# Extra window passes for edge tiles whose destinations span more than 128 nodes, with a run-time trip count computed in the setup phase

A Trainium2 kernel in raw Bass, reviewed for correctness before it was run.

## The reference

~~~python
import numpy as np
import jax
import jax.numpy as jnp
def _softmax(x, axis=-1):
    return jax.nn.softmax(x, axis=axis)
def _gelu(x):
    return jax.nn.gelu(x, approximate=True)
def _silu(x):
    return jax.nn.silu(x)
def _sigmoid(x):
    return jax.nn.sigmoid(x)
def _layernorm(x, axis=-1, eps=1e-05):
    m = jnp.mean(x, axis=axis, keepdims=True)
    v = jnp.var(x, axis=axis, keepdims=True)
    return (x - m) / jnp.sqrt(v + eps)
def _scatter_add(tgt, idx, src, axis=0):
    return tgt.at[idx].add(src)
def _segment_sum(src, seg, n):
    return jax.ops.segment_sum(src, seg, n)
kernel_name = 'mk_gnn_ffn_d1_gnn_r8_fc1e0b'
def setup_inputs(seed: int=0):
    np.random.seed(seed)
    _w = jnp.asarray
    def _rec_inputs():
        import jax
        import jax.numpy as jnp
        _gk = jax.random.key(seed)
        x = -0.0003713 + 1 * jax.random.normal(jax.random.fold_in(_gk, 1), (12500, 256), jnp.float32)
        src = jax.random.randint(jax.random.fold_in(_gk, 2), (200000,), 0, 12500, jnp.int32)
        dst = jnp.minimum((12500 * jax.random.uniform(jax.random.fold_in(_gk, 3), (200000,)) ** 2.0).astype(jnp.int32), 99999)
        _o = jnp.argsort(dst, stable=True)
        src = src[_o]
        dst = dst[_o]
        edge_weight = jax.random.uniform(jax.random.fold_in(_gk, 12), (200000,), jnp.float32, 0.0, 0.999998)
        return (x, src, dst, edge_weight)
    x, src, dst, edge_weight = _rec_inputs()
    def _L0_gnn_setup():
        import jax, jax.numpy as jnp
        import numpy as np
        EPS = 1e-05
        def _bn(x, gamma, beta):
            m = jnp.mean(x, axis=0)
            v = jnp.mean((x - m) ** 2, axis=0)
            return gamma * (x - m) * jax.lax.rsqrt(v + EPS) + beta
        def _hconv(x, src, dst, ew, w1, b1, w2, b2, g, b):
            h = jax.nn.relu(x @ w1 + b1)
            msg = ew[:, None] * h[src]
            agg = jax.ops.segment_sum(msg, dst, num_segments=x.shape[0])
            h = agg @ w2 + b2
            return jax.nn.relu(_bn(h, g, b))
        N, C, E = (6250, 256, 37500)
        key = jax.random.key(seed)
        ks = jax.random.split(key, 16)
        s = 1.0 / np.sqrt(C)
        inp = {'x': jax.random.normal(ks[0], (N, C), dtype=jnp.float32), 'hyperedge_index': jax.random.randint(ks[1], (2, E), 0, N, dtype=jnp.int32), 'hyperedge_weight': jax.random.uniform(ks[2], (E,), dtype=jnp.float32), 'c1_w1': jax.random.normal(ks[3], (C, C), dtype=jnp.float32) * s, 'c1_b1': jnp.zeros((C,), jnp.float32), 'c1_w2': jax.random.normal(ks[4], (C, C), dtype=jnp.float32) * s, 'c1_b2': jnp.zeros((C,), jnp.float32), 'c1_g': jnp.ones((C,), jnp.float32), 'c1_b': jnp.zeros((C,), jnp.float32), 'bn1_g': jnp.ones((C,), jnp.float32), 'bn1_b': jnp.zeros((C,), jnp.float32), 'c2_w1': jax.random.normal(ks[5], (C, C), dtype=jnp.float32) * s, 'c2_b1': jnp.zeros((C,), jnp.float32), 'c2_w2': jax.random.normal(ks[6], (C, C), dtype=jnp.float32) * s, 'c2_b2': jnp.zeros((C,), jnp.float32), 'c2_g': jnp.ones((C,), jnp.float32), 'c2_b': jnp.zeros((C,), jnp.float32), 'bn2_g': jnp.ones((C,), jnp.float32), 'bn2_b': jnp.zeros((C,), jnp.float32)}
        return inp
    _L0_gnn_all = _L0_gnn_setup()
    _L0_gnn_in = {k: v for k, v in _L0_gnn_all.items() if k in ('c1_w1', 'c1_b1', 'c1_w2', 'c1_b2', 'c1_g', 'c1_b', 'bn1_g', 'bn1_b', 'c2_w1', 'c2_b1', 'c2_w2', 'c2_b2', 'c2_g', 'c2_b', 'bn2_g', 'bn2_b')}
    del _L0_gnn_all
    def _L0_ffn_setup():
        import jax, jax.numpy as jnp
        import numpy as np
        BN_EPS = 0.001
        def _bn(h, g, b, m, v):
            return g * (h - m) * jax.lax.rsqrt(v + BN_EPS) + b
        key = jax.random.key(seed)
        ks = jax.random.split(key, 8)
        B, F, Df = (256, 64, 256)
        E, H, D = (8, 256, 256)
        s1 = 1.0 / np.sqrt(Df)
        s2 = 1.0 / np.sqrt(H)
        return {'x': jax.random.normal(ks[0], (B, F, Df), jnp.float32), 'Wr': jax.random.normal(ks[1], (Df, E), jnp.float32) * s1, 'br': jnp.zeros((E,), jnp.float32), 'W1': jax.random.normal(ks[2], (E, Df, H), jnp.float32) * s1, 'b1': jnp.zeros((E, H), jnp.float32), 'g1': jnp.ones((E, H), jnp.float32), 'be1': jnp.zeros((E, H), jnp.float32), 'm1': jnp.zeros((E, H), jnp.float32), 'v1': jnp.ones((E, H), jnp.float32), 'W2': jax.random.normal(ks[3], (E, H, H), jnp.float32) * s2, 'b2': jnp.zeros((E, H), jnp.float32), 'g2': jnp.ones((E, H), jnp.float32), 'be2': jnp.zeros((E, H), jnp.float32), 'm2': jnp.zeros((E, H), jnp.float32), 'v2': jnp.ones((E, H), jnp.float32), 'Wo': jax.random.normal(ks[4], (E, H, D), jnp.float32) * s2, 'bo': jnp.zeros((E, D), jnp.float32)}
    _L0_ffn_all = _L0_ffn_setup()
    _L0_ffn_in = {k: v for k, v in _L0_ffn_all.items() if k in ('Wr', 'br', 'W1', 'b1', 'g1', 'be1', 'm1', 'v1', 'W2', 'b2', 'g2', 'be2', 'm2', 'v2', 'Wo', 'bo')}
    del _L0_ffn_all
    return {'x': x, 'src': src, 'dst': dst, 'edge_weight': edge_weight, 'L0_gnn_c1_w1': _L0_gnn_in['c1_w1'], 'L0_gnn_c1_b1': _L0_gnn_in['c1_b1'], 'L0_gnn_c1_w2': _L0_gnn_in['c1_w2'], 'L0_gnn_c1_b2': _L0_gnn_in['c1_b2'], 'L0_gnn_c1_g': _L0_gnn_in['c1_g'], 'L0_gnn_c1_b': _L0_gnn_in['c1_b'], 'L0_gnn_bn1_g': _L0_gnn_in['bn1_g'], 'L0_gnn_bn1_b': _L0_gnn_in['bn1_b'], 'L0_gnn_c2_w1': _L0_gnn_in['c2_w1'], 'L0_gnn_c2_b1': _L0_gnn_in['c2_b1'], 'L0_gnn_c2_w2': _L0_gnn_in['c2_w2'], 'L0_gnn_c2_b2': _L0_gnn_in['c2_b2'], 'L0_gnn_c2_g': _L0_gnn_in['c2_g'], 'L0_gnn_c2_b': _L0_gnn_in['c2_b'], 'L0_gnn_bn2_g': _L0_gnn_in['bn2_g'], 'L0_gnn_bn2_b': _L0_gnn_in['bn2_b'], 'L0_ffn_Wr': _L0_ffn_in['Wr'], 'L0_ffn_br': _L0_ffn_in['br'], 'L0_ffn_W1': _L0_ffn_in['W1'], 'L0_ffn_b1': _L0_ffn_in['b1'], 'L0_ffn_g1': _L0_ffn_in['g1'], 'L0_ffn_be1': _L0_ffn_in['be1'], 'L0_ffn_m1': _L0_ffn_in['m1'], 'L0_ffn_v1': _L0_ffn_in['v1'], 'L0_ffn_W2': _L0_ffn_in['W2'], 'L0_ffn_b2': _L0_ffn_in['b2'], 'L0_ffn_g2': _L0_ffn_in['g2'], 'L0_ffn_be2': _L0_ffn_in['be2'], 'L0_ffn_m2': _L0_ffn_in['m2'], 'L0_ffn_v2': _L0_ffn_in['v2'], 'L0_ffn_Wo': _L0_ffn_in['Wo'], 'L0_ffn_bo': _L0_ffn_in['bo']}
def reference(x, src, dst, edge_weight, L0_gnn_c1_w1, L0_gnn_c1_b1, L0_gnn_c1_w2, L0_gnn_c1_b2, L0_gnn_c1_g, L0_gnn_c1_b, L0_gnn_bn1_g, L0_gnn_bn1_b, L0_gnn_c2_w1, L0_gnn_c2_b1, L0_gnn_c2_w2, L0_gnn_c2_b2, L0_gnn_c2_g, L0_gnn_c2_b, L0_gnn_bn2_g, L0_gnn_bn2_b, L0_ffn_Wr, L0_ffn_br, L0_ffn_W1, L0_ffn_b1, L0_ffn_g1, L0_ffn_be1, L0_ffn_m1, L0_ffn_v1, L0_ffn_W2, L0_ffn_b2, L0_ffn_g2, L0_ffn_be2, L0_ffn_m2, L0_ffn_v2, L0_ffn_Wo, L0_ffn_bo):
    import jax
    import jax.numpy as jnp
    def _L0_gnn_ref(x, hyperedge_index, hyperedge_weight, c1_w1, c1_b1, c1_w2, c1_b2, c1_g, c1_b, bn1_g, bn1_b, c2_w1, c2_b1, c2_w2, c2_b2, c2_g, c2_b, bn2_g, bn2_b):
        import jax, jax.numpy as jnp
        import numpy as np
        EPS = 1e-05
        def _bn(x, gamma, beta):
            m = jnp.mean(x, axis=0)
            v = jnp.mean((x - m) ** 2, axis=0)
            return gamma * (x - m) * jax.lax.rsqrt(v + EPS) + beta
        def _hconv(x, src, dst, ew, w1, b1, w2, b2, g, b):
            h = jax.nn.relu(x @ w1 + b1)
            msg = ew[:, None] * h[src]
            agg = jax.ops.segment_sum(msg, dst, num_segments=x.shape[0])
            h = agg @ w2 + b2
            return jax.nn.relu(_bn(h, g, b))
        src, dst = (hyperedge_index[0], hyperedge_index[1])
        residual = x
        h = _hconv(x, src, dst, hyperedge_weight, c1_w1, c1_b1, c1_w2, c1_b2, c1_g, c1_b)
        h = jax.nn.relu(_bn(h, bn1_g, bn1_b))
        h = _hconv(h, src, dst, hyperedge_weight, c2_w1, c2_b1, c2_w2, c2_b2, c2_g, c2_b)
        h = _bn(h, bn2_g, bn2_b)
        return jax.nn.relu(h + residual)
    def _L0_ffn_ref(x, Wr, br, W1, b1, g1, be1, m1, v1, W2, b2, g2, be2, m2, v2, Wo, bo):
        import jax, jax.numpy as jnp
        import numpy as np
        BN_EPS = 0.001
        def _bn(h, g, b, m, v):
            return g * (h - m) * jax.lax.rsqrt(v + BN_EPS) + b
        feat = jnp.mean(x, axis=0)
        w = jax.nn.softmax(feat @ Wr + br, axis=-1)
        h = jnp.einsum('bfd,edh->bfeh', x, W1) + b1
        h = jax.nn.relu(_bn(h, g1, be1, m1, v1))
        h = jnp.einsum('bfeh,ehk->bfek', h, W2) + b2
        h = jax.nn.relu(_bn(h, g2, be2, m2, v2))
        y = jnp.einsum('bfeh,ehd->bfed', h, Wo) + bo
        return jnp.einsum('bfed,fe->bfd', y, w)
    edge_index = jnp.stack([src, dst])
    x = x + _L0_gnn_ref(_layernorm(x, axis=-1), edge_index, edge_weight, L0_gnn_c1_w1, L0_gnn_c1_b1, L0_gnn_c1_w2, L0_gnn_c1_b2, L0_gnn_c1_g, L0_gnn_c1_b, L0_gnn_bn1_g, L0_gnn_bn1_b, L0_gnn_c2_w1, L0_gnn_c2_b1, L0_gnn_c2_w2, L0_gnn_c2_b2, L0_gnn_c2_g, L0_gnn_c2_b, L0_gnn_bn2_g, L0_gnn_bn2_b)
    x = x + _L0_ffn_ref(_layernorm(x, axis=-1)[None], L0_ffn_Wr, L0_ffn_br, L0_ffn_W1, L0_ffn_b1, L0_ffn_g1, L0_ffn_be1, L0_ffn_m1, L0_ffn_v1, L0_ffn_W2, L0_ffn_b2, L0_ffn_g2, L0_ffn_be2, L0_ffn_m2, L0_ffn_v2, L0_ffn_Wo, L0_ffn_bo)[0]
    return x
_drawn_inputs = setup_inputs
def setup_inputs(seed=0):
    import zlib
    import numpy as np
    out = dict(_drawn_inputs(seed))
    spreads = {'L0_gnn_c1_b1': (0.0, 0.1),
     'L0_gnn_c1_b2': (0.0, 0.8),
     'L0_gnn_c1_g': (1.0, 0.6),
     'L0_gnn_c1_b': (0.0, 0.1),
     'L0_gnn_bn1_g': (1.0, 0.2),
     'L0_gnn_bn1_b': (0.0, 0.1),
     'L0_gnn_c2_b1': (0.0, 0.1),
     'L0_gnn_c2_b2': (0.0, 0.8),
     'L0_gnn_c2_g': (1.0, 0.6),
     'L0_gnn_c2_b': (0.0, 0.1),
     'L0_gnn_bn2_g': (1.0, 0.2),
     'L0_gnn_bn2_b': (0.0, 0.1),
     'L0_ffn_br': (0.0, 0.416),
     'L0_ffn_b1': (0.0, 0.561),
     'L0_ffn_g1': (1.0, 0.544),
     'L0_ffn_be1': (0.0, 0.572),
     'L0_ffn_m1': (0.0, 0.559),
     'L0_ffn_v1': (1.0, 0.6),
     'L0_ffn_b2': (0.0, 0.4),
     'L0_ffn_g2': (1.0, 0.2),
     'L0_ffn_be2': (0.0, 0.42),
     'L0_ffn_m2': (0.0, 0.415),
     'L0_ffn_v2': (1.0, 0.6),
     'L0_ffn_bo': (0.0, 0.3)}
    factors = {}
    for name, (base, spread) in spreads.items():
        noise = np.random.default_rng([zlib.crc32(name.encode()), seed]).standard_normal(out[name].shape)
        drawn = base * np.exp(spread * noise) if base else spread * noise
        out[name] = jnp.asarray(drawn.astype(out[name].dtype))
    for name, factor in factors.items():
        out[name] = (out[name] * factor).astype(out[name].dtype)
    return out
~~~

## The kernel before

This version passed the check below.

~~~python
def build(nc, a, out):
    import numpy as np
    import concourse.bass as bass
    from concourse import mybir
    from contextlib import ExitStack
    fp32, f32r, i32 = mybir.dt.float32, mybir.dt.float32r, mybir.dt.int32
    ALU, ACT, AX = mybir.AluOpType, mybir.ActivationFunctionType, mybir.AxisListType
    P = 128
    N, C = a["x"].shape
    E = a["src"].shape[0]
    NX = a["L0_ffn_Wr"].shape[1]
    KC = C // P
    TPC = 4
    CH = TPC * P
    NCH = -(-N // CH)
    ET = -(-E // P)
    EB = -(-ET // P)
    LN_EPS, BN_EPS, FFN_EPS = 1e-5, 1e-5, 1e-3
    assert C == KC * P and N > P and E > P
    def nodes(c):
        return min(CH, N - c * CH)
    def tiles(c):
        return [(j, min(P, nodes(c) - j * P)) for j in range(-(-nodes(c) // P))]
    def groups(c):
        full, rest = divmod(nodes(c), P)
        return ([(0, full, P)] if full else []) + ([(full, 1, rest)] if rest else [])
    top = ExitStack()
    class Stream:
        def __init__(self, name, by=1):
            self.sem, self.n, self.by = top.enter_context(nc.semaphore(name)), 0, by
    streams = {}
    def stream(name, by=1):
        if name not in streams:
            streams[name] = Stream(name, by)
        return streams[name]
    queues = {e: [] for e in ("sync", "scalar", "vector", "gpsimd", "tensor")}
    waited = {}
    def step(engine, signal, waits, fn):
        need = {}
        for w in waits:
            if w is not None:
                need[w[0]] = max(need.get(w[0], 0), w[1])
        todo = [(s, v) for s, v in need.items() if waited.get((engine, s), 0) < v]
        for s, v in todo:
            waited[(engine, s)] = v
        token = None
        if signal is not None:
            signal.n += signal.by
            token = (signal, signal.n)
        def emit(eng):
            for s, v in todo:
                eng.wait_ge(s.sem, v)
            ins = fn(eng)
            if signal is not None:
                ins.then_inc(signal.sem, signal.by)
        queues[engine].append(emit)
        return token
    def run_block():
        with nc.Block() as block:
            for name in queues:
                def body(eng, todo=list(queues[name])):
                    for emit in todo:
                        emit(eng)
                getattr_free[name](block)(body)
                queues[name].clear()
    getattr_free = {
        "sync": lambda b: b.sync, "scalar": lambda b: b.scalar, "vector": lambda b: b.vector,
        "gpsimd": lambda b: b.gpsimd, "tensor": lambda b: b.tensor,
    }
    def dma(engine, name, waits, dst, src):
        return step(engine, stream(name, 16), waits, lambda g: g.dma_start(dst, src))
    def dve(name, waits, fn):
        return step("vector", stream(name), waits, fn)
    def act(name, waits, fn):
        return step("scalar", stream(name), waits, fn)
    def pool(name, waits, fn):
        return step("gpsimd", stream(name), waits, fn)
    def pe(name, waits, fns):
        def emit(g):
            for f in fns:
                ins = f(g)
            return ins
        return step("tensor", stream(name), waits, emit)
    def mm(o, l, r, start, stop):
        return lambda g: nc.tensor.matmul(o, l, r, start=start, stop=stop)
    def tr(o, i, ident_rows):
        return lambda g: nc.tensor.transpose(o, i, ident_rows)
    def rows_of(dram, c, buf, write):
        for j, k, r in groups(c):
            lo = c * CH + j * P
            d = dram[lo:lo + k * r, :].rearrange("(k p) n -> p k n", p=r)
            s = buf[0:r, j:j + k, :]
            yield (d, s) if write else (s, d)
    with top:
        def sb(ctx, name, shape, dt=fp32):
            return ctx.enter_context(nc.sbuf_tensor(name, shape, dt))
        def ps(ctx, name, shape):
            return ctx.enter_context(nc.psum_tensor(name, shape, fp32))
        h_dram = [nc.dram_tensor(f"h{i}", (N, C), fp32, kind="Internal").ap() for i in range(2)]
        x1_dram = nc.dram_tensor("x1", (N, C), fp32, kind="Internal").ap()
        base_dram = nc.dram_tensor("tile_base", (EB, P), i32, kind="Internal").ap()
        ident = sb(top, "ident", [P, P])
        eps_ln = sb(top, "eps_ln", [P, 1])
        eps_ffn = sb(top, "eps_ffn", [P, 1])
        ones_row = sb(top, "ones_row", [1, P])
        ln1 = sb(top, "ln1", [P, NCH * TPC, 2])
        conv_p = sb(top, "conv_p", [P, 10 * KC])
        ffn_p = [sb(top, f"ffn_p{i}", [P, 5 * NX * KC]) for i in range(2)]
        wr_raw = sb(top, "wr_raw", [P, KC, NX])
        br_all = sb(top, "br_all", [P, NX])
        bo_sb = sb(top, "bo_sb", [NX, C])
        conv_names = [f"L0_gnn_{n}" for c in "12" for n in (f"c{c}_b2", f"c{c}_g", f"c{c}_b", f"bn{c}_g", f"bn{c}_b")]
        def conv_col(layer, which, m):
            i = KC * (5 * layer + which) + m
            return conv_p[:, i:i + 1]
        def conv_cols(layer, which):
            i = KC * (5 * layer + which)
            return conv_p[:, i:i + KC]
        convs = ExitStack()
        w1 = [sb(convs, f"w1_{i}", [P, KC, C]) for i in range(2)]
        w2 = [sb(convs, f"w2_{i}", [P, KC, C]) for i in range(2)]
        b1_all = [sb(convs, f"b1_{i}", [P, C]) for i in range(2)]
        AW = N + P
        agg = sb(convs, "agg", [P, KC, AW])
        edges = ExitStack()
        src_col = sb(edges, "src_col", [P, EB * P], i32)
        rel_col = sb(edges, "rel_col", [P, EB * P])
        ew_col = sb(edges, "ew_col", [P, EB * P])
        base_row = sb(edges, "base_row", [1, EB * P], i32)
        lane = sb(edges, "lane", [P, P])
        with ExitStack() as s:
            raw = {n: sb(s, f"{n}_raw", [P, EB, P], dt) for n, dt in (("src", i32), ("dst", i32), ("ew", fp32))}
            src_f = sb(s, "src_f", [P, EB, P])
            dst_f = sb(s, "dst_f", [P, EB, P])
            tile_min = sb(s, "tile_min", [P, EB])
            base_i = sb(s, "base_i", [EB, P], i32)
            prow = [sb(s, f"prow{i}", [P, P]) for i in range(3)]
            brow = sb(s, "brow", [1, 2 * C + NX])
            pt = [ps(s, f"pt{i}", [P, 512]) for i in range(4)]
            zi = pool("init", [], lambda g: g.memset(ident[:, :], 0.0))
            ident_ready = pool("init", [zi], lambda g: g.affine_select(
                out=ident[:, :], in_=ident[:, :], compare_op=ALU.not_equal, fill=1.0, base=0,
                pattern=[[-1, P]], channel_multiplier=1))
            pool("init", [], lambda g: g.memset(eps_ln[:, :], LN_EPS))
            pool("init", [], lambda g: g.memset(eps_ffn[:, :], FFN_EPS))
            ones_ready = pool("init", [], lambda g: g.memset(ones_row[:, :], 1.0))
            pool("init", [], lambda g: g.iota(lane[:, :], pattern=[[1, P]], base=0, channel_multiplier=0,
                                              allow_small_or_imprecise_dtypes=True))
            agg_zero = pool("init", [], lambda g: g.memset(agg[:, :, :], 0.0))
            clear = [dve("clear", [], lambda g, r=r: g.memset(r[:, EB - 1, :], 0)) for r in raw.values()]
            loaded = {}
            full_blocks, last_tiles, last_edges = ET // P, (E - (ET // P) * P * P) // P, E % P
            for n, dram in (("src", a["src"]), ("dst", a["dst"]), ("ew", a["edge_weight"])):
                lo = full_blocks * P * P
                t = [dma("sync", f"ld_{n}", [], raw[n][:, 0:full_blocks, :],
                         dram[0:lo].rearrange("(b p e) -> p b e", p=P, e=P))]
                if last_tiles:
                    t.append(dma("sync", f"ld_{n}", [clear[-1]], raw[n][0:last_tiles, EB - 1, :],
                                 dram[lo:lo + last_tiles * P].rearrange("(p e) -> p e", e=P)))
                if last_edges:
                    lo += last_tiles * P
                    tail = dram[lo:E].rearrange("(p e) -> p e", p=1)
                    t.append(dma("sync", f"ld_{n}", [clear[-1]],
                                 raw[n][last_tiles:last_tiles + 1, EB - 1, 0:last_edges], tail))
                    if n == "dst":
                        need = P - last_edges
                        t.append(dma("sync", f"ld_{n}", [],
                                     raw[n][last_tiles:last_tiles + 1, EB - 1, last_edges:P],
                                     dram[E - need:E].rearrange("(p e) -> p e", p=1)))
                loaded[n] = t[-1]
            t = None
            for layer in range(2):
                for w, n in ((w1, "w1"), (w2, "w2")):
                    dma("scalar", "ld_w", [], w[layer][:, :, :],
                        a[f"L0_gnn_c{layer + 1}_{n}"].rearrange("(k p) n -> p k n", p=P))
                t = dma("scalar", "ld_par", [], brow[0:1, layer * C:(layer + 1) * C],
                        a[f"L0_gnn_c{layer + 1}_b1"].rearrange("(p n) -> p n", p=1))
            dma("scalar", "ld_par", [], brow[0:1, 2 * C:2 * C + NX], a["L0_ffn_br"].rearrange("(p n) -> p n", p=1))
            dma("scalar", "ld_par", [], bo_sb[:, :], a["L0_ffn_bo"])
            dma("scalar", "ld_par", [], wr_raw[:, :, :], a["L0_ffn_Wr"].rearrange("(k p) n -> p k n", p=P))
            for i, n in enumerate(conv_names):
                dma("scalar", "ld_par", [], prow[2][KC * i:KC * (i + 1), :], a[n].rearrange("(m p) -> m p", p=P))
            for layer in range(2):
                for i, n in enumerate(("g", "b", "be", "m", "v")):
                    w = NX * KC
                    params = dma("scalar", "ld_par", [], prow[layer][w * i:w * (i + 1), :],
                                 a[f"L0_ffn_{n}{layer + 1}"].rearrange("e (m p) -> (e m) p", p=P))
            weights_loaded = (stream("ld_w"), stream("ld_w").n)
            pars = []
            for i, (dst, w) in enumerate(((ffn_p[0], 5 * NX * KC), (ffn_p[1], 5 * NX * KC), (conv_p, 10 * KC))):
                turned = pe("p_par", [params, ident_ready], [tr(pt[i][:, 0:w], prow[i][0:w, :], ident[0:w, 0:w])])
                pars.append(dve("v_par", [turned], lambda g, dst=dst, i=i, w=w: g.tensor_copy(dst[:, :], pt[i][:, 0:w])))
            for i, (dst, lo, w) in enumerate(((b1_all[0], 0, C), (b1_all[1], C, C), (br_all, 2 * C, NX))):
                spread = pe("p_par", [ones_ready, pars[i]],
                            [mm(pt[i][:, 0:w], ones_row[:, :], brow[0:1, lo:lo + w], True, True)])
                par_done = dve("v_par", [spread], lambda g, dst=dst, i=i, w=w: g.tensor_copy(dst[:, :], pt[i][:, 0:w]))
            c_src = dve("v_idx", [loaded["src"], clear[-1]], lambda g: g.tensor_copy(src_f[:, :, :], raw["src"][:, :, :]))
            c_dst = dve("v_idx", [loaded["dst"], clear[-1]], lambda g: g.tensor_copy(dst_f[:, :, :], raw["dst"][:, :, :]))
            t_min = dve("v_idx", [c_dst], lambda g: g.tensor_reduce(tile_min[:, :], dst_f[:, :, :], AX.X, ALU.min))
            for b in range(EB):
                rel = dve("v_idx", [t_min], lambda g, b=b: g.tensor_scalar(
                    dst_f[:, b, :], dst_f[:, b, :], tile_min[:, b:b + 1], None, ALU.subtract))
            tb = pe("p_idx", [t_min, ident_ready, par_done], [tr(pt[3][0:EB, 0:P], tile_min[:, :], ident[:, :])])
            base_ready = dve("v_idx", [tb], lambda g: g.tensor_copy(base_i[:, :], pt[3][0:EB, 0:P]))
            stored = dma("sync", "st_base", [base_ready], base_dram, base_i[:, :])
            base_loaded = dma("sync", "ld_base", [stored], base_row[:, :],
                              base_dram.rearrange("(o b) p -> o (b p)", o=1))
            freed = [par_done, par_done, par_done, base_ready]
            n = 0
            for srcbuf, dstbuf, ready in ((src_f, src_col, c_src), (raw["ew"], ew_col, loaded["ew"]), (dst_f, rel_col, rel)):
                for b in range(0, EB, 4):
                    k = min(4, EB - b)
                    q = n % 4
                    turned = pe("p_idx", [ready, freed[q]],
                                [tr(pt[q][:, i * P:(i + 1) * P], srcbuf[:, b + i, :], ident[:, :]) for i in range(k)])
                    f = lambda g, dstbuf=dstbuf, b=b, k=k, q=q: g.tensor_copy(
                        dstbuf[:, b * P:(b + k) * P], pt[q][:, 0:k * P])
                    freed[q] = dve("v_idx", [turned], f)
                    n += 1
            dve("seen", [base_loaded, weights_loaded, params], lambda g: g.memset(base_i[0:1, 0:1], 0))
            run_block()
        def row_stats(tag, c, x, stats, mv, waits):
            for j, r in tiles(c):
                t = dve(f"{tag}_st", waits, lambda g, j=j, r=r: g.bn_stats(stats[0:r, j, :], x[0:r, j, :]))
            for j, r in tiles(c):
                t2 = dve(f"{tag}_ag", [t], lambda g, j=j, r=r: g.bn_aggr(mv[0:r, j, :], stats[0:r, j, :]))
            for j, k, r in groups(c):
                t3 = act(f"{tag}_sd", [t2], lambda g, j=j, k=k, r=r: g.activation(
                    mv[0:r, j:j + k, 1], mv[0:r, j:j + k, 1], ACT.Sqrt, bias=eps_ln[0:r, :]))
            for j, k, r in groups(c):
                t4 = dve(f"{tag}_rs", [t3], lambda g, j=j, k=k, r=r: g.reciprocal(
                    mv[0:r, j:j + k, 1], mv[0:r, j:j + k, 1]))
            return t4
        def normalize(tag, c, dst, x, mv, waits):
            for j, r in tiles(c):
                t = dve(f"{tag}_nm", waits, lambda g, j=j, r=r: g.tensor_scalar(
                    dst[0:r, j, :], x[0:r, j, :], mv[0:r, j, 0:1], mv[0:r, j, 1:2], ALU.subtract, ALU.mult))
            return t
        def hidden_rows(tag, c, colsT, w, bias, hbuf, pH, h_out, col_ready, pH_free, hbuf_free):
            prod = pe(f"{tag}_h", [col_ready, pH_free],
                      [mm(pH[0:r, j, :], colsT[:, k, j * P:j * P + r], w[:, k, :], k == 0, k == KC - 1)
                       for j, r in tiles(c) for k in range(KC)])
            for j, k, r in groups(c):
                biased = dve(f"{tag}_hb", [prod, hbuf_free], lambda g, j=j, k=k, r=r: g.tensor_tensor(
                    hbuf[0:r, j:j + k, :], pH[0:r, j:j + k, :],
                    bias[0:r, :].unsqueeze(1).broadcast_to([r, k, C]), ALU.add))
            for j, k, r in groups(c):
                relu = act(f"{tag}_hr", [biased], lambda g, j=j, k=k, r=r: g.activation(
                    hbuf[0:r, j:j + k, :], hbuf[0:r, j:j + k, :], ACT.Relu))
            for d, sbuf in rows_of(h_out, c, hbuf, True):
                st = dma("sync", f"{tag}_hst{c % 2}", [relu], d, sbuf)
            return prod, biased, st
        with ExitStack() as s:
            X = [sb(s, f"a_x{i}", [P, TPC, C]) for i in range(2)]
            Y = [sb(s, f"a_y{i}", [P, TPC, C]) for i in range(2)]
            YT = [sb(s, f"a_yt{i}", [P, KC, CH]) for i in range(2)]
            H = [sb(s, f"a_h{i}", [P, TPC, C]) for i in range(2)]
            ST = [sb(s, f"a_st{i}", [P, TPC, 6]) for i in range(2)]
            pT = [ps(s, f"a_pt{i}", [P, KC, CH]) for i in range(2)]
            pH = [ps(s, f"a_ph{i}", [P, TPC, C]) for i in range(2)]
            normed, turned, evac, prod, biased, hst = {}, {}, {}, {}, {}, {}
            front, back = [], []
            for c in range(NCH + 1):
                if c < NCH:
                    b = c % 2
                    mv = ln1[:, c * TPC:(c + 1) * TPC, :]
                    for d, sbuf in rows_of(a["x"], c, X[b], False):
                        ld = dma("sync", f"a_ld{b}", [normed.get(c - 2)], d, sbuf)
                    rs = row_stats("a", c, X[b], ST[b], mv, [ld])
                    normed[c] = normalize("a", c, Y[b], X[b], mv, [rs, turned.get(c - 2)])
                    turned[c] = pe("a_t", [normed[c], evac.get(c - 2)],
                                   [tr(pT[b][:, k, j * P:j * P + r], Y[b][0:r, j, k * P:(k + 1) * P], ident[0:r, 0:r])
                                    for j, r in tiles(c) for k in range(KC)])
                    nn = nodes(c)
                    evac[c] = act("a_ev", [turned[c], prod.get(c - 2)], lambda g, b=b, nn=nn: g.activation(
                        YT[b][:, :, 0:nn], pT[b][:, :, 0:nn], ACT.Copy))
                if c >= 1:
                    q = c - 1
                    prod[q], biased[q], hst[q] = hidden_rows(
                        "a", q, YT[q % 2], w1[0], b1_all[0], H[q % 2], pH[q % 2], h_dram[0],
                        evac[q], biased.get(q - 2), hst.get(q - 2))
            step("sync", stream("fence"), [hst[NCH - 1], hst[NCH - 2]], lambda g: g.nop())
            run_block()
        def aggregate(layer):
            R, RO, RP = 10, 4, 4
            with ExitStack() as s:
                G = [sb(s, f"g{layer}_{i}", [P, C]) for i in range(R)]
                OH = [sb(s, f"oh{layer}_{i}", [P, P]) for i in range(RO)]
                pA = [ps(s, f"pa{layer}_{i}", [P, 512]) for i in range(RP)]
                sums, onehot, added = {}, {}, {}
                t = f"g{layer}"
                LAG = 2
                regs = {}
                BATCH = 16
                def load_bases(g, e):
                    if not regs:
                        regs["r"] = [g.alloc_register(f"{t}_base{i}") for i in range(BATCH)]
                    k = min(BATCH, ET - e)
                    return g.load(regs["r"][0:k], base_row[0:1, e:e + k])
                for e in range(ET + LAG):
                    if e < ET:
                        gathered = step("gpsimd", stream(f"{t}_ga{e % R}", 16), [sums.get(e - R)],
                                        lambda g, e=e: g.indirect_dma_start(
                                            G[e % R][:, :], None, h_dram[layer],
                                            bass.IndirectOffsetOnAxis(ap=src_col[:, e:e + 1], axis=0)))
                        onehot[e] = dve(f"{t}_oh", [sums.get(e - RO)], lambda g, e=e: g.tensor_scalar(
                            OH[e % RO][:, :], lane[:, :], rel_col[:, e:e + 1], ew_col[:, e:e + 1],
                            ALU.is_equal, ALU.mult))
                        sums[e] = pe(f"{t}_mm", [gathered, onehot[e], added.get(e - RP)],
                                     [mm(pA[e % RP][:, k * P:(k + 1) * P], G[e % R][:, k * P:(k + 1) * P],
                                         OH[e % RO][:, :], True, True) for k in range(KC)])
                    if e >= LAG:
                        q = e - LAG
                        def add(g, q=q):
                            if q % BATCH == 0:
                                load_bases(g, q)
                            base = g.snap(regs["r"][q % BATCH], min_val=0, max_val=N - 1)
                            win = agg[:, :, bass.ds(base, P)]
                            return g.tensor_tensor(win, win, pA[q % RP][:, 0:KC * P].rearrange(
                                "p (k n) -> p k n", k=KC), ALU.add)
                        added[q] = dve(f"{t}_add", [sums[q], added.get(q - 1)], add)
                run_block()
        def norm_terms(tag, layer, which, stats, scale, shift, waits):
            mv = tag_mv[tag]
            for m in range(KC):
                t = dve("bn_ag", waits, lambda g, m=m: g.bn_aggr(
                    mv[:, m, :], stats[:, m, :, :].rearrange("p c s -> p (c s)")))
            t = act("bn_sd", [t], lambda g: g.activation(mv[:, :, 1], mv[:, :, 1], ACT.Sqrt, bias=eps_ln[:, :]))
            t = dve("bn_tm", [t], lambda g: g.reciprocal(mv[:, :, 1], mv[:, :, 1]))
            t = dve("bn_tm", [t], lambda g: g.tensor_tensor(scale[:, :], mv[:, :, 1], conv_cols(layer, which), ALU.mult))
            t = dve("bn_tm", [t], lambda g: g.tensor_tensor(mv[:, :, 0], mv[:, :, 0], scale[:, :], ALU.mult))
            return dve("bn_tm", [t], lambda g: g.tensor_tensor(shift[:, :], conv_cols(layer, which + 1), mv[:, :, 0], ALU.subtract))
        tag_mv = {}
        def conv_tail(layer, s, sc2, sh2):
            t = f"c{layer}"
            pZ = [ps(s, f"{t}_pz{i}", [P, KC, CH]) for i in range(2)]
            stats = [sb(s, f"{t}_st{i}", [P, KC, NCH, 6]) for i in range(2)]
            for i in range(2):
                tag_mv[f"{t}{i}"] = sb(s, f"{t}_mv{i}", [P, KC, 2])
            sc1, sh1 = sb(s, f"{t}_sc1", [P, KC]), sb(s, f"{t}_sh1", [P, KC])
            ev, st = {}, None
            for c in range(NCH):
                nn, lo = nodes(c), c * CH
                prod = pe(f"{t}_z", [ev.get(c - 2)],
                          [mm(pZ[c % 2][:, m, 0:nn], w2[layer][:, k, m * P:(m + 1) * P], agg[:, k, lo:lo + nn],
                              k == 0, k == KC - 1) for m in range(KC) for k in range(KC)])
                for m in range(KC):
                    ev[c] = act(f"{t}_ze", [prod], lambda g, m=m, nn=nn, lo=lo, c=c: g.activation(
                        agg[:, m, lo:lo + nn], pZ[c % 2][:, m, 0:nn], ACT.Identity, bias=conv_col(layer, 0, m)))
                for m in range(KC):
                    st = dve(f"{t}_zs", [ev[c]], lambda g, m=m, nn=nn, lo=lo, c=c: g.bn_stats(
                        stats[0][:, m, c, :], agg[:, m, lo:lo + nn]))
            terms = norm_terms(f"{t}0", layer, 1, stats[0], sc1, sh1, [st])
            for c in range(NCH):
                nn, lo = nodes(c), c * CH
                for m in range(KC):
                    u = act(f"{t}_u", [terms], lambda g, m=m, nn=nn, lo=lo: g.activation(
                        agg[:, m, lo:lo + nn], agg[:, m, lo:lo + nn], ACT.Relu, bias=sh1[:, m:m + 1],
                        scale=sc1[:, m:m + 1]))
                    st = dve(f"{t}_us", [u], lambda g, m=m, nn=nn, lo=lo, c=c: g.bn_stats(
                        stats[1][:, m, c, :], agg[:, m, lo:lo + nn]))
            return norm_terms(f"{t}1", layer, 3, stats[1], sc2, sh2, [st])
        aggregate(0)
        with ExitStack() as s:
            sc2, sh2 = sb(s, "b_sc2", [P, KC]), sb(s, "b_sh2", [P, KC])
            VT = [sb(s, f"b_v{i}", [P, KC, CH]) for i in range(2)]
            H = [sb(s, f"b_h{i}", [P, TPC, C]) for i in range(2)]
            pH = [ps(s, f"b_ph{i}", [P, TPC, C]) for i in range(2)]
            terms = conv_tail(0, s, sc2, sh2)
            prod, biased, hst, vt = {}, {}, {}, {}
            for c in range(NCH + 1):
                if c < NCH:
                    nn, lo, b = nodes(c), c * CH, c % 2
                    for m in range(KC):
                        vt[c] = act("b_v", [terms, prod.get(c - 2)], lambda g, m=m, nn=nn, lo=lo, b=b: g.activation(
                            VT[b][:, m, 0:nn], agg[:, m, lo:lo + nn], ACT.Relu, bias=sh2[:, m:m + 1],
                            scale=sc2[:, m:m + 1]))
                    pool("b_clr", [vt[c]], lambda g, lo=lo, nn=nn, c=c: g.memset(
                        agg[:, :, lo:(lo + nn if c < NCH - 1 else AW)], 0.0))
                if c >= 1:
                    q = c - 1
                    prod[q], biased[q], hst[q] = hidden_rows(
                        "b", q, VT[q % 2], w1[1], b1_all[1], H[q % 2], pH[q % 2], h_dram[1],
                        vt[q], biased.get(q - 2), hst.get(q - 2))
            step("sync", stream("fence"), [hst[NCH - 1], hst[NCH - 2]], lambda g: g.nop())
            run_block()
        aggregate(1)
        edges.close()
        with ExitStack() as s:
            sc2, sh2 = sb(s, "d_sc2", [P, KC]), sb(s, "d_sh2", [P, KC])
            QT = [sb(s, f"d_q{i}", [P, KC, CH]) for i in range(2)]
            X = [sb(s, f"d_x{i}", [P, TPC, C]) for i in range(2)]
            Y = [sb(s, f"d_y{i}", [P, TPC, C]) for i in range(2)]
            pR = [ps(s, f"d_pr{i}", [P, TPC, C]) for i in range(2)]
            terms = conv_tail(1, s, sc2, sh2)
            turned, summed, stored = {}, {}, {}
            for c in range(NCH):
                nn, lo, b = nodes(c), c * CH, c % 2
                mv = ln1[:, c * TPC:(c + 1) * TPC, :]
                for d, sbuf in rows_of(a["x"], c, X[b], False):
                    ld = dma("sync", f"d_ld{b}", [summed.get(c - 2)], d, sbuf)
                for m in range(KC):
                    q = act("d_q", [terms, turned.get(c - 2)], lambda g, m=m, nn=nn, lo=lo, b=b: g.activation(
                        QT[b][:, m, 0:nn], agg[:, m, lo:lo + nn], ACT.Identity, bias=sh2[:, m:m + 1],
                        scale=sc2[:, m:m + 1]))
                turned[c] = pe("d_t", [q, summed.get(c - 2)],
                               [tr(pR[b][0:r, j, k * P:(k + 1) * P], QT[b][:, k, j * P:j * P + r], ident[:, :])
                                for j, r in tiles(c) for k in range(KC)])
                nm = normalize("d", c, Y[b], X[b], mv, [ld, stored.get(c - 2)])
                for j, k, r in groups(c):
                    a1 = dve("d_a", [nm, turned[c]], lambda g, j=j, k=k, r=r, b=b: g.tensor_tensor(
                        Y[b][0:r, j:j + k, :], pR[b][0:r, j:j + k, :], Y[b][0:r, j:j + k, :], ALU.add))
                for j, k, r in groups(c):
                    summed[c] = dve("d_s", [a1], lambda g, j=j, k=k, r=r, b=b: g.scalar_tensor_tensor(
                        Y[b][0:r, j:j + k, :], Y[b][0:r, j:j + k, :], 0.0, X[b][0:r, j:j + k, :], ALU.max, ALU.add))
                for d, sbuf in rows_of(x1_dram, c, Y[b], True):
                    stored[c] = dma("scalar", f"d_st{b}", [summed[c]], d, sbuf)
            step("sync", stream("fence"), [stored[NCH - 1], stored[NCH - 2]], lambda g: g.nop())
            run_block()
        convs.close()
        with ExitStack() as s:
            names = ("W1", "W2", "Wo")
            whi = {n: sb(s, f"{n}_hi", [P, NX, KC, C], f32r) for n in names}
            wlo = {n: sb(s, f"{n}_lo", [P, NX, KC, C], f32r) for n in names}
            wst = [sb(s, f"wst{i}", [P, KC, C]) for i in range(2)]
            wrh, wrl = sb(s, "wrh", [P, KC, NX], f32r), sb(s, "wrl", [P, KC, NX], f32r)
            scale = [sb(s, f"f_sc{i}", [P, NX * KC]) for i in range(2)]
            shift = [sb(s, f"f_sh{i}", [P, NX * KC]) for i in range(2)]
            x1 = [sb(s, f"f_x{i}", [P, TPC, C]) for i in range(2)]
            y = sb(s, "f_y", [P, TPC, C])
            yhi = [sb(s, f"f_yh{i}", [P, KC, CH], f32r) for i in range(2)]
            ylo = [sb(s, f"f_yl{i}", [P, KC, CH], f32r) for i in range(2)]
            hf = [sb(s, f"f_hf{i}", [P, KC, CH]) for i in range(2)]
            hhi = [[sb(s, f"f_hh{l}{i}", [P, KC, CH], f32r) for i in range(2)] for l in range(2)]
            hlo = [[sb(s, f"f_hl{l}{i}", [P, KC, CH], f32r) for i in range(2)] for l in range(2)]
            ST = sb(s, "f_st", [P, TPC, 6])
            MV = sb(s, "f_mv", [P, TPC, 2])
            lg = sb(s, "f_lg", [P, TPC, NX])
            ex = sb(s, "f_ex", [P, TPC, NX])
            mx = sb(s, "f_mx", [P, TPC])
            sm = sb(s, "f_sm", [P, TPC])
            gate = [sb(s, f"f_gate{i}", [P, TPC, NX]) for i in range(2)]
            gT = sb(s, "f_gt", [NX, CH])
            p1 = ps(s, "f_p1", [P, KC, CH])
            p2 = ps(s, "f_p2", [P, KC, CH])
            p3 = ps(s, "f_p3", [P, TPC, C])
            pm = ps(s, "f_pm", [P, KC * CH])
            for l in range(2):
                w = NX * KC
                g_, b_, be_, m_, v_ = (ffn_p[l][:, i * w:(i + 1) * w] for i in range(5))
                t = act("f_sd", [], lambda g, v_=v_: g.activation(v_, v_, ACT.Sqrt, bias=eps_ffn[:, :]))
                t = dve("f_tm", [t], lambda g, v_=v_: g.reciprocal(v_, v_))
                t = dve("f_tm", [t], lambda g, v_=v_, g_=g_, l=l: g.tensor_tensor(scale[l][:, :], v_, g_, ALU.mult))
                t1 = dve("f_tm", [], lambda g, b_=b_, m_=m_: g.tensor_tensor(b_, b_, m_, ALU.subtract))
                t = dve("f_tm", [t1], lambda g, b_=b_, l=l: g.tensor_tensor(b_, b_, scale[l][:, :], ALU.mult))
                terms = dve("f_tm", [t], lambda g, b_=b_, be_=be_, l=l: g.tensor_tensor(shift[l][:, :], b_, be_, ALU.add))
            t = act("f_wr", [], lambda g: g.activation(wrh[:, :, :], wr_raw[:, :, :], ACT.Copy))
            wr_ready = dve("f_wl", [t], lambda g: g.tensor_tensor(
                wrl[:, :, :], wr_raw[:, :, :], wrh[:, :, :].bitcast(fp32), ALU.subtract))
            w_ready, w_n = {}, 0
            w_split = {}
            def split_weight(n, e):
                i = len(w_ready)
                b = i % 2
                ld = dma("sync", f"f_wld{b}", [w_split.get(i - 2)], wst[b][:, :, :],
                         a[f"L0_ffn_{n}"][e].rearrange("(k p) n -> p k n", p=P))
                hi = act("f_wh", [ld], lambda g: g.activation(whi[n][:, e, :, :], wst[b][:, :, :], ACT.Copy))
                w_split[i] = w_ready[n, e] = dve("f_wl", [hi], lambda g: g.tensor_tensor(
                    wlo[n][:, e, :, :], wst[b][:, :, :], whi[n][:, e, :, :].bitcast(fp32), ALU.subtract))
            NS = NCH * NX
            y_ready, gate_ready, acc_ready = {}, {}, {}
            l1, l2, l3, h1_ready, h2_ready, p1_free, p2_free, acc, stored = ({} for _ in range(9))
            pend = {}
            def load_x1(c):
                for d, sbuf in rows_of(x1_dram, c, x1[c % 2], False):
                    pend["x1", c] = dma("sync", f"f_ld{c % 2}", [stored.get(c - 2)], d, sbuf)
            def pre_norm(c):
                rs = row_stats("f", c, x1[c % 2], ST, MV, [pend["x1", c], pend.get(("y", c - 1))])
                pend["y", c] = normalize("f", c, y, x1[c % 2], MV, [rs, pend.get(("yt", c - 1))])
            def pre_turn(c):
                b, nn = c % 2, nodes(c)
                pend["yt", c] = t = pe("f_yt", [pend["y", c], pend.get(("pm", c - 1))],
                                       [tr(pm[:, k * CH + j * P:k * CH + j * P + r], y[0:r, j, k * P:(k + 1) * P],
                                           ident[0:r, 0:r]) for j, r in tiles(c) for k in range(KC)])
                v = pm[:, :].rearrange("p (k n) -> p k n", k=KC)[:, :, 0:nn]
                h = act("f_yh", [t, l1.get(c * NX - NX - 1)], lambda g: g.activation(yhi[b][:, :, 0:nn], v, ACT.Copy))
                y_ready[c] = dve("f_yl", [h], lambda g: g.tensor_tensor(
                    ylo[b][:, :, 0:nn], v, yhi[b][:, :, 0:nn].bitcast(fp32), ALU.subtract))
            def pre_gate(c):
                b = c % 2
                lgp = pm[:, 0:TPC * NX].rearrange("p (j e) -> p j e", e=NX)
                prods = [(yhi[b], wrh), (yhi[b], wrl), (ylo[b], wrh)]
                t = pe("f_lg", [y_ready[c], wr_ready],
                       [mm(lgp[0:r, j, :], u[:, k, j * P:j * P + r], w[:, k, :], i == 0 and k == 0, i == 2 and k == KC - 1)
                        for j, r in tiles(c) for i, (u, w) in enumerate(prods) for k in range(KC)])
                for j, k, r in groups(c):
                    t1 = dve("f_g", [t, pend.get(("ex", c - 1))], lambda g, j=j, k=k, r=r: g.tensor_tensor(
                        lg[0:r, j:j + k, :], lgp[0:r, j:j + k, :],
                        br_all[0:r, :].unsqueeze(1).broadcast_to([r, k, NX]), ALU.add))
                pend["lg", c] = t1
                for j, k, r in groups(c):
                    t2 = dve("f_g", [t1], lambda g, j=j, k=k, r=r: g.tensor_reduce(
                        mx[0:r, j:j + k], lg[0:r, j:j + k, :], AX.X, ALU.max))
                for j, k, r in groups(c):
                    t3 = dve("f_g", [t2], lambda g, j=j, k=k, r=r: g.tensor_tensor(
                        lg[0:r, j:j + k, :], lg[0:r, j:j + k, :],
                        mx[0:r, j:j + k].unsqueeze(2).broadcast_to([r, k, NX]), ALU.subtract))
                for j, k, r in groups(c):
                    t4 = act("f_ex", [t3, gate_ready.get(c - 1)], lambda g, j=j, k=k, r=r: g.activation(
                        ex[0:r, j:j + k, :], lg[0:r, j:j + k, :], ACT.Exp))
                pend["ex", c] = t4
                for j, k, r in groups(c):
                    t5 = dve("f_g", [t4], lambda g, j=j, k=k, r=r: g.tensor_reduce(
                        sm[0:r, j:j + k], ex[0:r, j:j + k, :], AX.X, ALU.add))
                for j, k, r in groups(c):
                    t6 = dve("f_g", [t5], lambda g, j=j, k=k, r=r: g.reciprocal(sm[0:r, j:j + k], sm[0:r, j:j + k]))
                for j, k, r in groups(c):
                    gate_ready[c] = dve("f_g", [t6], lambda g, j=j, k=k, r=r, b=b: g.tensor_tensor(
                        gate[b][0:r, j:j + k, :], ex[0:r, j:j + k, :],
                        sm[0:r, j:j + k].unsqueeze(2).broadcast_to([r, k, NX]), ALU.mult))
            def pre_bias_turn(c):
                b, nn = c % 2, nodes(c)
                t = pe("f_gt", [gate_ready[c]],
                       [tr(pm[0:NX, CH + j * P:CH + j * P + r], gate[b][0:r, j, :], ident[0:r, 0:r]) for j, r in tiles(c)])
                pend["gt", c] = act("f_ge", [t, pend.get(("bo", c - 1))], lambda g: g.activation(
                    gT[:, 0:nn], pm[0:NX, CH:CH + nn], ACT.Copy))
            def pre_bias(c):
                b = c % 2
                v = pm[:, :].rearrange("p (j n) -> p j n", n=C)
                pend["bo", c] = t = pe("f_bo", [pend["gt", c], pend["lg", c]],
                                       [mm(v[0:r, j, :], gT[:, j * P:j * P + r], bo_sb[:, :], True, True) for j, r in tiles(c)])
                for j, k, r in groups(c):
                    pend["pm", c] = acc_ready[c] = dve("f_ac", [t], lambda g, j=j, k=k, r=r: g.tensor_tensor(
                        x1[b][0:r, j:j + k, :], v[0:r, j:j + k, :], x1[b][0:r, j:j + k, :], ALU.add))
            def three(w, xh, xl, e, c, o):
                nn = nodes(c)
                pr = [(whi[w], xh), (whi[w], xl), (wlo[w], xh)]
                return [mm(o[:, m, 0:nn], ww[:, e, k, m * P:(m + 1) * P], xx[:, k, 0:nn], i == 0 and k == 0,
                           i == 2 and k == KC - 1)
                        for m in range(KC) for i, (ww, xx) in enumerate(pr) for k in range(KC)]
            def hidden(l, p, prod, i, c, e, reader):
                nn, b = nodes(c), i % 2
                for m in range(KC):
                    col = slice(e * KC + m, e * KC + m + 1)
                    hi = act(f"f_a{l}", [prod, reader, terms], lambda g, m=m, col=col: g.activation(
                        hhi[l][b][:, m, 0:nn], p[:, m, 0:nn], ACT.Relu, bias=shift[l][:, col], scale=scale[l][:, col]))
                for m in range(KC):
                    col = slice(e * KC + m, e * KC + m + 1)
                    full = act(f"f_a{l}", [pend.get(("lo", l))], lambda g, m=m, col=col: g.activation(
                        hf[l][:, m, 0:nn], p[:, m, 0:nn], ACT.Relu, bias=shift[l][:, col], scale=scale[l][:, col]))
                lo = dve(f"f_l{l}", [full], lambda g: g.tensor_tensor(
                    hlo[l][b][:, :, 0:nn], hf[l][:, :, 0:nn], hhi[l][b][:, :, 0:nn].bitcast(fp32), ALU.subtract))
                pend["lo", l] = lo
                return full, lo
            load_x1(0)
            pre_norm(0)
            pre_turn(0)
            pre_gate(0)
            pre_bias_turn(0)
            pre_bias(0)
            load_x1(1)
            for n in names:
                split_weight(n, 0)
            for i in range(NS + 2):
                c, e = divmod(i, NX)
                if i < NS:
                    if c == 0 and e + 1 < NX:
                        for n in names:
                            split_weight(n, e + 1)
                    l1[i] = pe("f_m1", [y_ready[c], w_ready["W1", e], p1_free.get(i - 1)],
                               three("W1", yhi[c % 2], ylo[c % 2], e, c, p1))
                    p1_free[i], h1_ready[i] = hidden(0, p1, l1[i], i, c, e, l2.get(i - 2))
                    if c + 1 < NCH:
                        if e == 2 and c + 1 > 1:
                            load_x1(c + 1)
                        if e == 3:
                            pre_norm(c + 1)
                        if e == 4:
                            pre_turn(c + 1)
                        if e == 5:
                            pre_gate(c + 1)
                        if e == 6:
                            pre_bias_turn(c + 1)
                        if e == 7:
                            pre_bias(c + 1)
                if 1 <= i <= NS:
                    q = i - 1
                    cq, eq = divmod(q, NX)
                    l2[q] = pe("f_m2", [h1_ready[q], w_ready["W2", eq], p2_free.get(q - 1)],
                               three("W2", hhi[0][q % 2], hlo[0][q % 2], eq, cq, p2))
                    p2_free[q], h2_ready[q] = hidden(1, p2, l2[q], q, cq, eq, l3.get(q - 2))
                if i >= 2:
                    q = i - 2
                    cq, eq = divmod(q, NX)
                    b = q % 2
                    pr = [(hhi[1][b], whi["Wo"]), (hhi[1][b], wlo["Wo"]), (hlo[1][b], whi["Wo"])]
                    l3[q] = pe("f_m3", [h2_ready[q], w_ready["Wo", eq], acc.get(q - 1)],
                               [mm(p3[0:r, j, :], xx[:, k, j * P:j * P + r], ww[:, eq, k, :], n == 0 and k == 0,
                                   n == 2 and k == KC - 1)
                                for j, r in tiles(cq) for n, (xx, ww) in enumerate(pr) for k in range(KC)])
                    for j, r in tiles(cq):
                        acc[q] = dve("f_c3", [l3[q], acc_ready[cq] if eq == 0 else acc[q - 1]],
                                     lambda g, j=j, r=r, cq=cq, eq=eq: g.scalar_tensor_tensor(
                                         x1[cq % 2][0:r, j, :], p3[0:r, j, :], gate[cq % 2][0:r, j, eq:eq + 1],
                                         x1[cq % 2][0:r, j, :], ALU.mult, ALU.add))
                    if eq == NX - 1:
                        for d, sbuf in rows_of(out, cq, x1[cq % 2], True):
                            stored[cq] = dma("sync", f"f_st{cq % 2}", [acc[q]], d, sbuf)
            step("sync", stream("fence"), [stored[NCH - 1], stored[NCH - 2]], lambda g: g.nop())
            run_block()
def kernel(**inputs):
    import numpy as np
    import concourse.bacc as bacc
    from concourse import mybir
    from concourse.bass_utils import run_bass_kernel_spmd
    nc = bacc.Bacc("TRN2", target_bir_lowering=False, num_devices=1)
    arrays, aps = {}, {}
    for name, value in inputs.items():
        v = np.ascontiguousarray(value)
        arrays[f"in_{name}"] = v
        aps[name] = nc.dram_tensor(f"in_{name}", v.shape, mybir.dt.from_np(v.dtype), kind="ExternalInput").ap()
    out = nc.dram_tensor("out_x", arrays["in_x"].shape, mybir.dt.float32, kind="ExternalOutput").ap()
    build(nc, aps, out)
    r = run_bass_kernel_spmd(nc, [arrays], core_ids=[0])
    return r.results[0]["out_x"]
~~~

## The change

The aggregation adds each 128-edge tile into one 128-node window of `agg` that starts at the tile's smallest destination, so a tile with a wider span would lose its far edges. The setup now computes the widest span over all tiles and shifts it right by 7 to get the number of further windows, kept in `far`. After the unrolled aggregation, GpSimd, TensorE and VectorE each read that count and repeat gather, one-hot, matmul and add over all tiles for every further window. When the count is zero, all three skip the loops.

~~~diff
--- before.py
+++ after.py
@@ -127,13 +127,16 @@
         rel_col = sb(edges, "rel_col", [P, EB * P])
         ew_col = sb(edges, "ew_col", [P, EB * P])
         base_row = sb(edges, "base_row", [1, EB * P], i32)
         lane = sb(edges, "lane", [P, P])
+        far = sb(edges, "far", [1, 1], i32)
         with ExitStack() as s:
             raw = {n: sb(s, f"{n}_raw", [P, EB, P], dt) for n, dt in (("src", i32), ("dst", i32), ("ew", fp32))}
             src_f = sb(s, "src_f", [P, EB, P])
             dst_f = sb(s, "dst_f", [P, EB, P])
             tile_min = sb(s, "tile_min", [P, EB])
+            tile_max = sb(s, "tile_max", [P, EB])
+            span = sb(s, "span", [P, 1])
             base_i = sb(s, "base_i", [EB, P], i32)
             prow = [sb(s, f"prow{i}", [P, P]) for i in range(3)]
             brow = sb(s, "brow", [1, 2 * C + NX])
             pt = [ps(s, f"pt{i}", [P, 512]) for i in range(4)]
@@ -196,12 +199,19 @@
                 par_done = dve("v_par", [spread], lambda g, dst=dst, i=i, w=w: g.tensor_copy(dst[:, :], pt[i][:, 0:w]))
             c_src = dve("v_idx", [loaded["src"], clear[-1]], lambda g: g.tensor_copy(src_f[:, :, :], raw["src"][:, :, :]))
             c_dst = dve("v_idx", [loaded["dst"], clear[-1]], lambda g: g.tensor_copy(dst_f[:, :, :], raw["dst"][:, :, :]))
             t_min = dve("v_idx", [c_dst], lambda g: g.tensor_reduce(tile_min[:, :], dst_f[:, :, :], AX.X, ALU.min))
+            m = dve("v_idx", [c_dst], lambda g: g.tensor_reduce(tile_max[:, :], dst_f[:, :, :], AX.X, ALU.max))
+            m = dve("v_idx", [m, t_min], lambda g: g.tensor_tensor(tile_max[:, :], tile_max[:, :], tile_min[:, :], ALU.subtract))
+            m = dve("v_idx", [m], lambda g: g.tensor_reduce(span[:, :], tile_max[:, :], AX.X, ALU.max))
+            m = pe("p_idx", [m, ident_ready, par_done], [tr(pt[3][0:1, 0:P], span[:, :], ident[:, :])])
+            m = dve("v_idx", [m], lambda g: g.tensor_reduce(span[0:1, :], pt[3][0:1, 0:P], AX.X, ALU.max))
+            m = dve("v_idx", [m], lambda g: g.tensor_copy(far[:, :], span[0:1, :]))
+            m = dve("v_idx", [m], lambda g: g.tensor_single_scalar(far[:, :], far[:, :], P.bit_length() - 1, ALU.arith_shift_right))
             for b in range(EB):
                 rel = dve("v_idx", [t_min], lambda g, b=b: g.tensor_scalar(
                     dst_f[:, b, :], dst_f[:, b, :], tile_min[:, b:b + 1], None, ALU.subtract))
-            tb = pe("p_idx", [t_min, ident_ready, par_done], [tr(pt[3][0:EB, 0:P], tile_min[:, :], ident[:, :])])
+            tb = pe("p_idx", [t_min, ident_ready, m], [tr(pt[3][0:EB, 0:P], tile_min[:, :], ident[:, :])])
             base_ready = dve("v_idx", [tb], lambda g: g.tensor_copy(base_i[:, :], pt[3][0:EB, 0:P]))
             stored = dma("sync", "st_base", [base_ready], base_dram, base_i[:, :])
             base_loaded = dma("sync", "ld_base", [stored], base_row[:, :],
                               base_dram.rearrange("(o b) p -> o (b p)", o=1))
@@ -318,9 +328,79 @@
                             win = agg[:, :, bass.ds(base, P)]
                             return g.tensor_tensor(win, win, pA[q % RP][:, 0:KC * P].rearrange(
                                 "p (k n) -> p k n", k=KC), ALU.add)
                         added[q] = dve(f"{t}_add", [sums[q], added.get(q - 1)], add)
+                far_windows(layer, s, G[0], OH[0], pA[0])
                 run_block()
+        def far_windows(layer, s, G, OH, pA):
+            t = f"x{layer}"
+            idx = sb(s, f"{t}_idx", [P, 1], i32)
+            rel_w = sb(s, f"{t}_rel", [P, EB * P])
+            rel_e, ew_e = sb(s, f"{t}_rel_e", [P, 1]), sb(s, f"{t}_ew_e", [P, 1])
+            base_f = sb(s, f"{t}_base_f", [1, EB * P])
+            base_w = sb(s, f"{t}_base_w", [1, EB * P], i32)
+            sem = {n: top.enter_context(nc.semaphore(f"{t}_{n}"))
+                   for n in ("idx", "gathered", "onehot", "sums", "added", "fixed", "turn")}
+            def take(g, name, value=1):
+                g.wait_ge(sem[name], value)
+                g.sem_clear(sem[name])
+            def loops(g):
+                count = g.alloc_register(f"{t}_far")
+                g.load(count, far[0:1, 0:1])
+                return count
+            def pool_loop(g):
+                count = loops(g)
+                with g.If_ne(count, 0):
+                    with g.Fori(0, count):
+                        with g.Fori(0, ET) as e:
+                            g.tensor_copy(idx[:, :], src_col[:, bass.ds(e, 1)]).then_inc(sem["idx"], 1)
+                            take(g, "idx")
+                            g.indirect_dma_start(G[:, :], None, h_dram[layer], bass.IndirectOffsetOnAxis(
+                                ap=idx[:, :], axis=0)).then_inc(sem["gathered"], 16)
+                            take(g, "added")
+                return g.nop()
+            def pe_loop(g):
+                count = loops(g)
+                with g.If_ne(count, 0):
+                    with g.Fori(0, count):
+                        with g.Fori(0, ET):
+                            take(g, "gathered", 16)
+                            take(g, "onehot")
+                            for k in range(KC):
+                                ins = nc.tensor.matmul(pA[:, k * P:(k + 1) * P], G[:, k * P:(k + 1) * P], OH[:, :],
+                                                       start=True, stop=True)
+                            ins.then_inc(sem["sums"], 1)
+                return g.nop()
+            def dve_loop(g):
+                def done(ins):
+                    ins.then_inc(sem["fixed"], 1)
+                    take(g, "fixed")
+                count = loops(g)
+                with g.If_ne(count, 0):
+                    done(g.tensor_copy(rel_w[:, :], rel_col[:, :]))
+                    done(g.tensor_copy(base_f[:, :], base_row[:, :]))
+                    with g.Fori(0, count):
+                        done(g.tensor_scalar(rel_w[:, :], rel_w[:, :], float(P), None, ALU.subtract))
+                        done(g.tensor_scalar(base_f[:, :], base_f[:, :], float(P), float(N), ALU.add, ALU.min))
+                        done(g.tensor_copy(base_w[:, :], base_f[:, :]))
+                        with g.Fori(0, ET) as e:
+                            done(g.tensor_copy(rel_e[:, :], rel_w[:, bass.ds(e, 1)]))
+                            done(g.tensor_copy(ew_e[:, :], ew_col[:, bass.ds(e, 1)]))
+                            g.tensor_scalar(OH[:, :], lane[:, :], rel_e[:, :], ew_e[:, :], ALU.is_equal,
+                                            ALU.mult).then_inc(sem["onehot"], 1)
+                            base = g.value_load(base_w[0:1, bass.ds(e, 1)], min_val=0, max_val=N)
+                            take(g, "sums")
+                            win = agg[:, :, bass.ds(base, P)]
+                            g.tensor_tensor(win, win, pA[:, 0:KC * P].rearrange("p (k n) -> p k n", k=KC),
+                                            ALU.add).then_inc(sem["turn"], 1)
+                            take(g, "turn")
+                            g.sem_inc(sem["added"], 1)
+                return g.nop()
+            last_add, last_sum = stream(f"g{layer}_add"), stream(f"g{layer}_mm")
+            done_add, done_sum = (last_add, last_add.n), (last_sum, last_sum.n)
+            step("gpsimd", None, [done_sum], pool_loop)
+            step("vector", None, [done_add, done_sum], dve_loop)
+            step("tensor", None, [done_add], pe_loop)
         def norm_terms(tag, layer, which, stats, scale, shift, waits):
             mv = tag_mv[tag]
             for m in range(KC):
                 t = dve("bn_ag", waits, lambda g, m=m: g.bn_aggr(
~~~

## The check

The check is the build for the chip, then a run in the instruction-level simulator with its race detector on. The run must end, and the outputs must be finite and agree with the reference within bounds. The ways it can end:

A. it passes
B. a data race: two accesses to the same memory (SBUF, PSUM or DRAM) that nothing orders, a PSUM bank conflict among them
C. a semaphore race: a wait that different increments can meet, or an increment or clear that is not ordered with a wait and can change what the wait sees
D. deadlock or hang: instructions wait on each other for ever, whether the build finds the cycle, the simulator stops, or the run times out
E. NaN or inf turns up in an output or on the way
F. wrong values: finite, but they differ from the reference by more than the check allows
G. a read of memory that was never written or still holds another tile's data, or an access out of bounds
H. the build refuses the kernel: no space, an operand or instruction that the hardware rules do not allow, or a check of the builder such as low-precision accumulation
I. the chip stops the program with an error

## The review, before the run

**What executes with these inputs.** `dst` is `12500*u**2`, sorted, so the thinnest density is at the top: 200000/(2·12500) = 8 edges per node. A 128-edge tile there spans about 16 nodes with a spread near 1.4, and lower nodes are denser. Rows 27..127 of block 12 are cleared to 0, so their span is 0. The tail tile's `dst` is padded with real final destinations. The maximum is therefore in the twenties, `far` is 0, and `with g.If_ne(count, 0)` skips all three bodies. Only the setup chain, three register loads per layer and the branches run, but the loop bodies must still build.

**Setup chain on `v_idx`.** The counts are `c_src` 1, `c_dst` 2, `t_min` 3, max reduce 4, subtract 5, span 6, PSUM reduce 7, copy 8, shift 9.
- The in-place `rel` writes to `dst_f` name only `t_min`. They sit behind the shift, which waited for 8, so the max reduce (4) has finished reading `dst_f`.
- `span[0:1, :]` is rewritten after a wait on the PE transpose that reads it.
- `pt[3]` holds the span transpose first. The base transpose now waits on `m` (9), after VectorE read the bank at 7. The parameter spreads use only `pt[0..2]`.
- There is no cycle: PE waits 6, VectorE waits `p_idx` 1, PE waits 9.

**Shapes and values.** `span` is written on all 128 partitions before the transpose to `[1, 128]`, the same form as the existing `[13, 128]` one. `P.bit_length() - 1` is 7, and the shift is an int32 operation in place. Spans are exact in fp32.

**Reading `far` across blocks.** It is written by VectorE in the setup block and loaded by three engines two blocks later. `conv_p` and `src_col` already cross engines over a block end in the same way. Nothing writes `far` again, and `edges` closes only after `aggregate(1)`.

**End of the unrolled part.** GpSimd waits for all `g*_mm`, TensorE for all `g*_add`, VectorE for both. These are final counts of 1563 that were already reached in the old version.

**Loop protocol, if it ran.**
- `idx`: one increment, taken by GpSimd itself.
- `gathered`: 16 from one DMA, taken by PE.
- `onehot`, `sums` and `added`: one increment and one take per tile.
- GpSimd cannot overwrite `G` or `idx` before `added`, which follows `turn`, which follows `sums`.
- VectorE cannot rewrite `OH` before it takes `sums`. PE cannot rewrite `pA` before the next `onehot`, which follows `turn`.
- `base_w` is clamped to N, and `agg` has N+128 columns, so the last window fits.
- A clamped window adds zeros, since no destination is N or above.

**Space.** SBUF during aggregation is about 139 KiB of lasting tensors, 12 KiB of `G` and `OH`, and 20 KiB of new tensors. That is under the roughly 208 KiB the Trainium skill's SBUF page gives as usable. PSUM gains nothing. Semaphores go from about 117 streams to about 131, plus whatever the blocks take, of the 256 on the core, of which some are reserved.

**Names.** The semaphore and SBUF tensor both called `x0_idx` repeat a pattern the old kernel already had with `f_st`.

**Least trusted place.** The new control flow as the builder sees it. `g.alloc_register(f"{t}_far")` uses one name on three engines. A raw register serves as the `Fori` bound. VectorE carries 16 base registers per layer beside nested loop counters and dynamic addresses. No line of the old kernel shows `Fori`, `If_ne`, `sem_clear` or `value_load` working, so a refusal at build is the main risk. Register pressure itself looks moderate, because the batch registers are dead by then.

**Numerics.** The results of the executed path are unchanged.

A 0.79, B 0.03, C 0.03, D 0.03, E 0.005, F 0.015, G 0.01, H 0.08, I 0.01

Forecast: A

## The result

The version passed the check.

## Which parts matter

Each of these was run through the same check:

- the change without its part at lines 322 to 323 (from `run_block()`) of the kernel before: passed the check

## Why

**What runs on these inputs.** `far` is the widest tile span shifted right by 7, so it is nonzero only if some tile holds an edge 128 or more nodes above its minimum. `dst` is `12500*u**2`, sorted, and thinnest at the top with about 8 edges per node, so a 128-edge tile covers about 16 nodes there and fewer lower down. The count is 0 by that arithmetic; no run printed it.

The run without the part at lines 322 to 323, which holds the call and body of `far_windows`, also passed. That fits: no edge needs a further window here. The pass therefore covers the setup chain, the count loads, the skipped branches and the building of the loops.

**The bank `pt[3]`.** Two transposes now use it before the column transposes, which wait on `base_ready` for this bank. TensorE writes the span row and VectorE reduces it into `span[0:1, :]`. Then TensorE writes `tile_min` transposed, and its step is `[t_min, ident_ready, m]`. Here `m` is the shift, the ninth `v_idx` step, and the reduce of `pt[3]` is the seventh.

Had that step kept `par_done` in place of `m`, nothing would have held the second transpose behind the reduce. They could have met in one bank, and row 0 could have shown destination numbers instead of spans.

**In-place reuse in the chain.** The `rel` steps overwrite `dst_f` and name only `t_min`. They follow the max reduce (fourth step) on the same engine, and the shift before them has already waited for the eighth, so that read is done. `span` is rewritten only after the `p_idx` wait on the transpose that reads it. TensorE waits for step 6, VectorE then waits for `p_idx` 1, and TensorE waits for step 9, so there is no cycle.

**What enters the maximum.** There are 1563 tiles in 13 blocks. Block 12 holds 26 full rows and one of 64 edges; rows 27 to 127 are cleared to 0 and have span 0.

The partial row is filled for `dst` from `dram[E - need:E]`, which are real final destinations. Left at zero, that row would span nearly 12,499 and `far` would be 97, sending each layer through 97 times 1563 trips. The old code's padding now protects the trip count as well as the values.

**Reading `far`.** VectorE writes it in the setup block and three engines load it in later blocks. The kernel before already passed with `src_col` crossing a block end the same way. `far` lives in `edges`, closed after `aggregate(1)`.

**The loops, by reading only.** If the count were nonzero, `G[0]`, `OH[0]` and `pA[0]` would be reused behind `done_sum` and `done_add`. Within a trip each semaphore except `fixed` gets one increment (16 for the gather) and one `take`; `fixed` is taken straight after each of its increments. GpSimd starts its next trip after `added`, which VectorE raises after `turn`. The base is held to at most `N` by `ALU.min`, and `agg` has `N + P` columns.

**Not settled.** No run entered the loops. Their values, their `sem_clear` ordering under the race detector and their time with a nonzero count are not run. The leave-one-out pass shows the part is not needed for these inputs; it does not show that the part is right.

## On a chip

With these inputs a chip would take the same skip, so the nested loops, `sem_clear` and the loops' own dynamic windows stay untested there as well; nothing shown covers them. From the code, GpSimd's wait on `idx` before the gather is the wait that the Trainium skill's "GPSIMD Engine Reference" asks for when one Pool instruction reads partitions that another Q7 core wrote.

## The review in hindsight

The forecast was right. The deciding step was working out the span from the edge density ("The maximum is therefore in the twenties, `far` is 0"), which moved the risk from the loops to the setup chain and the build; the run without the loop part agrees with it. The review then closed the main hazard of the setup, the second use of `pt[3]`, by counting `v_idx` to 9.

It put its largest doubt on the builder accepting `Fori`, `If_ne`, `sem_clear` and one register name on three engines. The pass closes that for the build. Its walk through the loop protocol remains an argument from the code, and the review marked it so with "if it ran". Its SBUF and semaphore totals were estimates; the pass shows only that the kernel fits.

## What to carry to other kernels

When a change adds a path behind a run-time count, compute that count from the test inputs first: a pass says little about a body that is skipped, and a run with the part left out that also passes is a sign of this. Then check the code that always runs, above all a PSUM bank that gains a second use, where the later writer must wait on the earlier reader. Check too that padded or cleared entries cannot distort a minimum or maximum that sets a trip count.
